# A change to a kernel

A Trainium2 kernel in raw Bass. Each change is traced through the code before it is run; then its result is given, and at the end why.

## The inputs

From the reference program:

~~~python
kernel_name = 'mk_sandwich_d2_jaxref_r8_a08c00'
~~~

The reference program's inputs, by name, type and shape:

~~~text
L0_attn_x: float32 [8, 512, 128]
L0_attn_qkv_w: float32 [384, 128]
L0_attn_qkv_b: float32 [384]
L0_attn_out_w: float32 [128, 128]
L0_attn_out_b: float32 [128]
L0_ffn_base_w: float32 [128, 128]
L0_ffn_base_b: float32 [128]
L0_ffn_lora_A: float32 [128, 8]
L0_ffn_lora_B: float32 [8, 8, 128]
L0_ffn_router_w: float32 [8, 128]
L0_ffn_router_b: float32 [8]
L1_attn_time_decay: float32 [128]
L1_attn_time_mix_k: float32 [1, 1, 128]
L1_attn_time_mix_v: float32 [1, 1, 128]
L1_attn_time_mix_r: float32 [1, 1, 128]
L1_attn_Wk: float32 [128, 128]
L1_attn_Wv: float32 [128, 128]
L1_attn_Wr: float32 [128, 128]
L1_attn_Wo: float32 [128, 128]
L1_attn_ln_g: float32 [128]
L1_attn_ln_b: float32 [128]
L1_ffn_W_gate: float32 [128, 8]
L1_ffn_W1: float32 [8, 128, 512]
L1_ffn_b1: float32 [8, 512]
L1_ffn_W2: float32 [8, 512, 128]
L1_ffn_b2: float32 [8, 128]
~~~

## The kernel

This version passes the check below. Parts that the changes do not touch are left out, as marked.

~~~python
from contextlib import ExitStack
import numpy as np
import concourse.bass as bass
from concourse import mybir
F32 = mybir.dt.float32
BF16 = mybir.dt.bfloat16
ALU = mybir.AluOpType
ACT = mybir.ActivationFunctionType
AX = mybir.AxisListType
P = 128
BATCH, SEQ, D = 8, 512, 128
NT = SEQ // P
HEADS, DH = 16, 8
HG = 4
GROUPS = HEADS // HG
EXPERTS, HID = 8, 512
HB = HID // P
RANK, LORA_E = 8, 8
LORA_SCALE = 16.0 / RANK
EPS = 1e-5
WKV_EPS = 1e-8
SLOTS = [(0, 0), (0, 1), (1, 0), (1, 1), (0, 2), (2, 0)]
BIAS_ROW = DH * len(SLOTS)
MAX_ROW = BIAS_ROW + 3 * NT
CONST_ROWS = 3 * NT + 2
UNITS = HEADS * NT
LEAD = 8
STEPS = GROUPS * NT
BANK_MAX = (0, 1)
BANK_EXP = (2, 3)
BANK_OUT = 4
BANK_A, BANK_B, BANK_C = 5, 6, 7
EARLY_STEPS = 2
FILL = """lora_t lora_route lora_logits lora_exp lora_outer lora_outer_t lora_mm lora_stats lora_res
    - - wkv_norm wkv_t wkv_mix1 wkv_k wkv_v wkv_scan wkv_gate wkv_out wkv_stats wkv_res
# ... lines 36 to 71 stand in the diff
                yield "score_max", n, u
                u += 1
                if u == HG * NT + LEAD // 2:
                    yield "max_t", n, 0
    yield "expert_sum", q, None
    finish = iter([(f, q, None) for f in FINISH])
    for s in range(EARLY_STEPS):
        for h4 in range(HG):
            yield "score", n, (s, h4)
            if h4 % 2 and (f := next(finish, None)):
                yield f
        yield from step_end(n, s)
def step_end(i, s):
    if s > 0:
        yield "weigh", i, s - 1
# ... lines 87 to 101 stand in the diff
        if u + 1 == HG * NT + LEAD // 2:
            yield "max_t", 0, 0
    for s in range(EARLY_STEPS):
# ... lines 105 to 110 stand in the diff
            pieces[name](seq, arg) if arg is not None else pieces[name](seq)
def rounds(eng, pieces):
    run_pieces(opening(), pieces)
    run_pieces(timeline(None, 0, 1), pieces)
    with eng.Fori(0, BATCH - 2) as q:
        run_pieces(timeline(q, q + 1, q + 2), pieces)
    run_pieces(timeline(BATCH - 2, BATCH - 1, None), pieces)
    run_pieces(timeline(BATCH - 1, None, None), pieces)
def at(b, k, of):
    return b * of + k
def layer_norms_attention_lora_wkv_moe_kernel(nc, t):
    ctx = ExitStack()
    with ctx:
# ... lines 124 to 127 left out
        ps = ctx.enter_context(nc.psum_tensor("ps", [P, 8, SEQ], F32))
        def bank4(n, w=D):
            return ps[:, n, 0:NT * w].rearrange("p (t w) -> p t w", t=NT)
        ident = sb("ident", [P, P])
        identb = sb("identb", [P, P], BF16)
        diag = sb("diag", [P, HEADS, P], BF16)
        wq, wk, wv, wo = (sb(n, [P, D]) for n in ("wq", "wk", "wv", "wo"))
        bq, bk = sb("bq", [P, 1]), sb("bk", [P, 1])
        bv, bo = sb("bv", [P, D]), sb("bo", [P, D])
# ... lines 137 to 139 left out
        lora_b = sb("lora_b", [P, D])
        decay, ln_g, ln_b = sb("decay", [P, 1]), sb("ln_g", [P, 1]), sb("ln_b", [P, 1])
# ... lines 142 to 145 left out
        w2 = sb("w2", [P, EXPERTS * HB, D])
        b1 = sb("b1", [P, EXPERTS * HB])
        neg_b1 = sb("neg_b1", [P, EXPERTS * HB])
        b2x3 = sb("b2x3", [3 * EXPERTS, D])
        pick = sb("pick", [P, EXPERTS, P], BF16)
        skip = sb("skip", [3 * EXPERTS, D])
        skip_rest = sb("skip_rest", [3 * EXPERTS, 2, D])
        skip_parts = sb("skip_parts", [P, 3, D], BF16)
        ones = sb("ones", [P, SEQ])
        td = sb("td", [P, 1])
        free_marks = sb("free_marks", [P, 4])
        td_row = sb("td_row", [P, SEQ])
        minus_half = sb("minus_half", [P, NT])
        eps = sb("eps", [P, NT])
        x_in = sb("x_in", [P, NT, D])
        x_skip = sb("x_skip", [P, NT, D])
        x_attn = sb("x_attn", [P, NT, D])
        x_res = sb("x_res", [P, NT, D])
# ... lines 164 to 169 left out
        h_t = {n: sb(f"h_t_{n}", [P, SEQ]) for n in ("a", "b", "d")}
        qk = [sb(f"qk{i}", [P, SEQ]) for i in range(2)]
        qk_rest = [sb(f"qk_rest{i}", [P, SEQ]) for i in range(2)]
        qk_parts = [sb(f"qk_parts{i}", [P, 3, SEQ], BF16) for i in range(2)]
        q_stack = sb("q_stack", [P, HEADS, SEQ], BF16)
        k_stack = sb("k_stack", [P, HEADS, SEQ], BF16)
        v_aug = sb("v_aug", [P, NT, HEADS, 32])
        maxima = sb("maxima", [P, 2, HG * NT])
# ... lines 178 to 185 stand in the diff
        heads_all_t = sb("heads_all_t", [P, SEQ])
        attn = sb("attn", [P, NT, D])
        logits = sb("logits", [P, NT, LORA_E])
        route_max = sb("route_max", [P, NT])
        shifted = sb("shifted", [P, NT, LORA_E])
        route_exp = sb("route_exp", [P, NT, LORA_E])
# ... lines 192 to 195 left out
        outer = sb("outer", [P, NT, P])
# ... lines 197 to 199 left out
        rstd12 = sb("rstd12", [P, NT])
# ... lines 201 to 213 left out
        gate_sh = sb("gate_sh", [P, NT, EXPERTS])
        gate_exp = sb("gate_exp", [P, NT, EXPERTS])
        gate_kept = sb("gate_kept", [P, NT, EXPERTS])
        gate_sum = sb("gate_sum", [P, NT])
        gate_inv = sb("gate_inv", [P, NT])
        share = sb("share", [P, NT, EXPERTS])
        share_rest = sb("share_rest", [P, NT, EXPERTS])
        share_parts = sb("share_parts", [P, NT, P], BF16)
# ... lines 222 to 231 stand in the diff
            s2_ready probs_done pv_done ov_done heads_t_s heads_mm inv_s heads_s heads_all_mm heads_all_s
            attn_mm attn_s
            ht_b_mm ht_b rm_mm logits_s rmax_s rshift_s rexp_s rsum_s rinv_s gating_s mid_s outer_s
            outer_mm outer_t_s lora_mm
            c_var1 c_vareps2 c_rstd2 xs_mm xs_s delta_s mix_s wkv_k_mm wkv_v_mm wkv_r_mm expk_s expr_s kv_s
            den_s num_s deneps_s denr_s winv_s wkv_s wkvo_mm
            ht_d_mm ht_d gate_mm gates_s top_s chosen_s gshift_s gexp_s gkept_s gsum_s ginv_s share_s
            shi_s srest_s smid_s slo_s share_mm share_t_s row_mm row_s z_mm hidden_s y_mm y_s yt_mm
# ... lines 240 to 252 stand in the diff
            (w_gate[:], t["w_gate"]), (b1[:], t["b1"]),
            (b2x3[0:8, :], t["b2"]), (b2x3[8:16, :], t["b2"]), (b2x3[16:24, :], t["b2"]),
            (pick[:], t["pick"]),
# ... lines 256 to 278 stand in the diff
            def loads_x(i, n=None):
                if i is not None:
                    if not isinstance(i, int) or i > 0:
                        sp.wait_ge(S["res_a"], at(i, 0, 1))
                    fetch(x_skip, i, "x_skip_loaded")
# ... lines 284 to 296 stand in the diff
                                     t["parts"][i, pair[i]].rearrange("(h d) n -> d h n", d=DH)
                                     ).then_inc(S["stacks_loaded"], 16)
                sp.dma_start(q_stack[MAX_ROW:MAX_ROW + 2, :, :], t["q_rows"][3 * NT:3 * NT + 2]
                             ).then_inc(S["stacks_loaded"], 16)
            def max_rows(b, g):
                dst = q_stack[:, HG * g:HG * g + HG, :]
                sp.wait_ge(S["max_lo_s"], at(b, g + 1, GROUPS))
                for k, src in ((0, max_hi), (1, max_lo)):
                    sp.dma_start(dst[MAX_ROW + k:MAX_ROW + k + 1].rearrange("p h (i c) -> p (h i) c", c=P),
                                 src[:, g % 2, :]).then_inc(S[f"mrow{g % 2}"], 16)
            def store(b):
# ... lines 308 to 330 stand in the diff
                                   ).then_inc(S[f"vareps_{n}"], 1)
                pool.wait_ge(S[f"vareps_{n}"], at(b, 1, 1))
                pool.tensor_tensor(rstd[n][:], var_eps[n][:], minus_half[:], ALU.pow
                                   ).then_inc(S[f"rstd_{n}"], 1)
            def rsqrt_twice(b):
                pool.wait_ge(S["rstd_c"], at(b, 1, 1))
                pool.tensor_tensor(var1[:], moments["c"][:, :, 1], rstd["c"][:], ALU.mult).then_inc(S["c_var1"], 1)
                pool.wait_ge(S["c_var1"], at(b, 1, 2))
                pool.tensor_tensor(var1[:], var1[:], rstd["c"][:], ALU.mult).then_inc(S["c_var1"], 1)
                pool.wait_ge(S["c_var1"], at(b, 2, 2))
                pool.tensor_tensor(var1[:], var1[:], eps[:], ALU.add).then_inc(S["c_vareps2"], 1)
                pool.wait_ge(S["c_vareps2"], at(b, 1, 1))
                pool.tensor_tensor(rstd2[:], var1[:], minus_half[:], ALU.pow).then_inc(S["c_rstd2"], 1)
                pool.wait_ge(S["c_rstd2"], at(b, 1, 2))
                pool.tensor_tensor(rstd12[:], rstd2[:], rstd["c"][:], ALU.mult).then_inc(S["c_rstd2"], 1)
            def split_rest(b):
                for i in range(2):
                    pool.wait_ge(S["qk_hi"], at(b, i + 1, 2))
                    pool.tensor_tensor(qk_rest[i][:], qk[i][:], qk_parts[i][:, 0, :], ALU.subtract
                                       ).then_inc(S["qk_rest1"], 1)
            def split_low(b):
                for i in range(2):
                    pool.wait_ge(S["qk_mid"], at(b, i + 1, 2))
# ... lines 354 to 358 left out
            rounds(pool, {
                "pre_stats": lambda b: rsqrt(b, "a"), "qk_hi": split_rest, "qk_mid": split_low,
                "attn_stats": lambda b: rsqrt(b, "ao"), "attn_res": lambda b: rsqrt(b, "b"),
                "lora_stats": lambda b: rsqrt(b, "bo"), "lora_res": lora_res,
                "wkv_stats": lambda b: rsqrt(b, "co"), "wkv_res": lambda b: rsqrt(b, "d"),
# ... lines 364 to 371 stand in the diff
                               ).then_inc(S[f"ht_{n}"], 1)
            def high(b):
                for i in range(2):
                    act.wait_ge(S["qk_scaled"], at(b, i + 1, 2))
                    act.activation(qk_parts[i][:, 0, :], qk[i][:], ACT.Copy).then_inc(S["qk_hi"], 1)
            def middle(b):
                for i in range(2):
                    act.wait_ge(S["qk_rest1"], at(b, i + 1, 2))
                    act.activation(qk_parts[i][:, 1, :], qk_rest[i][:], ACT.Copy).then_inc(S["qk_mid"], 1)
            def exps(b, where):
                s, h = where
                if s >= 2 and h == 0:
                    act.wait_ge(S["pv_done"], at(b, s - 1, STEPS))
# ... lines 385 to 388 left out
            def head_out(b, g):
                act.wait_ge(S["pv_done"], at(b, NT * (g + 1), STEPS))
                act.activation(heads_t[:], ps[:, BANK_OUT, :], ACT.Copy).then_inc(S["heads_t_s"], 1)
            def heads_transposed(b):
                act.wait_ge(S["heads_all_mm"], at(b, 1, 1))
                act.activation(heads_all_t[:], ps[:, BANK_A, :], ACT.Copy).then_inc(S["heads_all_s"], 1)
            def route_exps(b):
                act.wait_ge(S["rshift_s"], at(b, 1, 1))
                act.activation(route_exp[:], shifted[:], ACT.Exp).then_inc(S["rexp_s"], 1)
            def outer_transposed(b):
                act.wait_ge(S["outer_mm"], at(b, 1, 1))
                act.activation(outer_t[:], ps[:, BANK_C, :], ACT.Copy).then_inc(S["outer_t_s"], 1)
# ... lines 401 to 404 left out
            def exp_keys(b):
                act.wait_ge(S["wkv_k_mm"], at(b, 1, 1))
                act.activation(exp_k[:], ps[:, BANK_C, :], ACT.Exp).then_inc(S["expk_s"], 1)
            def exp_receptance(b):
                act.wait_ge(S["wkv_r_mm"], at(b, 1, 1))
                act.activation(exp_r[:], ps[:, BANK_C, :], ACT.Exp, scale=-1.0).then_inc(S["expr_s"], 1)
            def gate_exps(b):
                act.wait_ge(S["gshift_s"], at(b, 1, 1))
                act.activation(gate_exp[:], gate_sh[:], ACT.Exp).then_inc(S["gexp_s"], 1)
            def shares_transposed(b):
                act.wait_ge(S["share_mm"], at(b, 1, 1))
                act.activation(share_t[:], ps[:, BANK_B, :].bitcast(BF16)[:, 0:SEQ], ACT.Copy
                               ).then_inc(S["share_t_s"], 1)
            def share_rows(b, k):
                for e in ROWS_AT.get(k, ()):
# ... lines 420 to 430 stand in the diff
                "wkv_t": wkv_transposed, "wkv_k": exp_keys, "wkv_v": exp_receptance,
                "moe_t": lambda b: transposed(b, "d"), "moe_exp": gate_exps, "share_t": shares_transposed,
# ... lines 433 to 457 stand in the diff
            def score_max(b, u):
# ... lines 459 to 464 stand in the diff
                mm(bank, q_stack[:, h, i * P:(i + 1) * P], k_stack[:, h, :], stop=False)
                mm(bank[:, i * P:(i + 1) * P], identb[:], diag[:, h, :], start=False
                   ).then_inc(S["s1_ready"], 1)
            def max_transpose(b, g):
                pe.wait_ge(S["s1_used"], at(b, 2 + (g + 1) * HG * NT, UNITS))
                if g >= 2:
                    pe.wait_ge(S["heads_s"], at(b, g - 1, GROUPS))
                pe.transpose(ps[0:HG * NT, BANK_A, 0:P], maxima[:, g % 2, :], ident[:]).then_inc(S["max_mm"], 1)
            def score(b, where):
                s, h4 = where
# ... lines 475 to 479 left out
                if j == 0 and h4 == 0:
                    pe.wait_ge(S[f"mrow{g % 2}"], at(b, g // 2 + 1, GROUPS // 2) * 32)
# ... lines 482 to 486 left out
            def weigh_values(b, s):
                g, j = s // NT, s % NT
                pe.wait_ge(S["probs_done"], at(b, 2 + HG * (s + 1), UNITS))
                if j == 0 and g > 0:
                    pe.wait_ge(S["heads_t_s"], at(b, g, GROUPS))
# ... lines 492 to 494 left out
                last.then_inc(S["pv_done"], 1)
            def head_transpose(b, g):
                pe.wait_ge(S["heads_t_s"], at(b, g + 1, GROUPS))
                if g > 0:
                    pe.wait_ge(S["heads_s"], at(b, g, GROUPS))
                if g < GROUPS - 1:
                    pe.wait_ge(S["max_lo_s"], at(b, g + 2, GROUPS))
# ... lines 502 to 504 left out
            def heads_all(b):
                pe.wait_ge(S["heads_s"], at(b, GROUPS, GROUPS))
# ... lines 507 to 510 left out
            def project_out(b):
# ... lines 512 to 514 left out
                last.then_inc(S["attn_mm"], 1)
# ... lines 516 to 532 left out
            def wkv_keys(b):
                pe.wait_ge(S["mix_s"], at(b, 1, 3))
                mm(ps[:, BANK_C, :], wkk[:], mixed[0][:]).then_inc(S["wkv_k_mm"], 1)
            def wkv_values(b):
                pe.wait_ge(S["mix_s"], at(b, 2, 3))
                mm(ps[:, BANK_B, :], wkv_[:], mixed[1][:]).then_inc(S["wkv_v_mm"], 1)
                pe.wait_ge(S["mix_s"], at(b, 3, 3))
                pe.wait_ge(S["expk_s"], at(b, 1, 1))
                mm(ps[:, BANK_C, :], wkr[:], mixed[2][:]).then_inc(S["wkv_r_mm"], 1)
# ... lines 542 to 551 left out
            def share_transpose(b):
# ... lines 553 to 555 left out
                for i in range(NT):
                    last = pe.transpose(shares[:, i * P:(i + 1) * P], share_parts[:, i, :], identb[:])
                last.then_inc(S["share_mm"], 1)
            def down(b, n):
                pe.wait_ge(S["hidden_s"], at(b, n + 1, UNITS_E))
                return mm(ps[:, BANK_OUT, :], w2[:, n, :], hidden[:, n % 2, :], start=False, stop=(n == UNITS_E - 1))
            def expert_block(b, n):
                for e in ROWS_AT.get(n, ()):
                    if e == 0:
# ... lines 565 to 576 stand in the diff
                    down(b, n - 1)
            def expert_sum(b):
                down(b, UNITS_E - 1).then_inc(S["y_mm"], 1)
            def expert_sum_transpose(b):
                pe.wait_ge(S["y_s"], at(b, 1, 1))
# ... lines 582 to 589 stand in the diff
                "lora_t": lambda b: transposes(b, "b", BANK_B, "ht_b_mm"), "lora_route": route,
                "lora_outer_t": outer_transpose, "lora_mm": lora_out,
                "wkv_t": lambda b: transposes(b, "c", BANK_B, "xs_mm"), "wkv_k": wkv_keys, "wkv_v": wkv_values,
                "wkv_out": wkv_out,
                "moe_t": lambda b: transposes(b, "d", BANK_C, "ht_d_mm"), "moe_gate": gate, "share_t": share_transpose,
# ... lines 595 to 633 stand in the diff
                last.then_inc(S[f"moments_{n}"], 1)
            def normalize(b, n, src, scale=None, ready=None):
                if ready is None:
                    scale = rstd[n]
                    dve.wait_ge(S[f"rstd_{n}"], at(b, 1, 1))
                else:
                    dve.wait_ge(*ready)
                for i in range(NT):
                    last = dve.tensor_scalar(normed[n][:, i, :], src[:, i, :], moments[n][:, i, 0:1],
                                             scale[:, i:i + 1], ALU.subtract, ALU.mult)
                last.then_inc(S[f"normed_{n}"], 1)
            def add_residual(b, n, base, out, done):
                dve.wait_ge(S[f"normed_{n}"], at(b, 1, 1))
                dve.tensor_tensor(out[:], base[:], normed[n][:], ALU.add).then_inc(S[done], 1)
# ... lines 648 to 658 stand in the diff
                                             ps[:, BANK_MAX[0], i * D:(i + 1) * D].rearrange("p (h d) -> p h d", d=DH),
                                             bv[:].rearrange("p (h d) -> p h d", d=DH), ALU.add)
                last.then_inc(S["v_done"], 1)
            def row_max(b, u):
                g = u // (HG * NT)
                dve.wait_ge(S["s1_ready"], at(b, u + 1, UNITS))
                dve.tensor_reduce(maxima[:, g % 2, u % (HG * NT):u % (HG * NT) + 1], ps[:, BANK_MAX[u % 2], :],
                                  AX.X, ALU.max).then_inc(S["s1_used"], 1)
            def max_parts(b, g):
                src = ps[0:HG * NT, BANK_A, 0:P]
                dve.wait_ge(S["max_mm"], at(b, g + 1, GROUPS))
                if g >= 2:
                    dve.wait_ge(S[f"mrow{g % 2}"], at(b, g // 2, GROUPS // 2) * 32)
                dve.tensor_scalar(max_hi[:, g % 2, :], src, -1.0, None, ALU.mult).then_inc(S["max_hi_s"], 1)
                dve.wait_ge(S["max_hi_s"], at(b, g + 1, GROUPS))
                dve.scalar_tensor_tensor(max_lo[:, g % 2, :], src, -1.0, max_hi[:, g % 2, :], ALU.mult, ALU.subtract
                                         ).then_inc(S["max_lo_s"], 1)
            def head_norm(b, g):
                cols = bank4(BANK_A).rearrange("p t (h c) -> p t h c", c=32)
                dve.wait_ge(S["heads_mm"], at(b, g + 1, GROUPS))
                dve.reciprocal(inv_sum[:], cols[:, :, :, DH]).then_inc(S["inv_s"], 1)
                dve.wait_ge(S["inv_s"], at(b, g + 1, GROUPS))
# ... lines 681 to 683 left out
            def step_max(b, where):
                s, h4 = where
# ... lines 686 to 688 left out
            def attn_stats(b):
                dve.wait_ge(S["attn_mm"], at(b, 1, 1))
# ... lines 691 to 695 left out
            def attn_res(b):
                normalize(b, "ao", attn)
                dve.wait_ge(S["x_skip_loaded"], at(b, 1, 1) * 16)
                add_residual(b, "ao", x_skip, x_attn, "res_a")
                norm_stats(b, "b", x_attn)
            def route_logits(b):
# ... lines 702 to 706 left out
                dve.tensor_scalar(mid[:], rm[:, :, LORA_E:], LORA_SCALE, None, ALU.mult).then_inc(S["mid_s"], 1)
# ... lines 708 to 710 left out
                dve.tensor_tensor(shifted[:], logits[:], route_max[:].unsqueeze(2).to_broadcast([P, NT, LORA_E]),
                                  ALU.subtract).then_inc(S["rshift_s"], 1)
            def route_outer(b):
                dve.wait_ge(S["rexp_s"], at(b, 1, 1))
                dve.tensor_reduce(route_sum[:], route_exp[:], AX.X, ALU.add).then_inc(S["rsum_s"], 1)
# ... lines 716 to 718 left out
                dve.tensor_tensor(gating[:], route_exp[:], route_inv[:].unsqueeze(2).to_broadcast([P, NT, LORA_E]),
                                  ALU.mult).then_inc(S["gating_s"], 1)
                dve.wait_ge(S["gating_s"], at(b, 1, 1))
                products = outer[:, :, 0:LORA_E * RANK].rearrange("p t (e r) -> p t e r", r=RANK)
                dve.tensor_tensor(products, gating[:].unsqueeze(3).to_broadcast([P, NT, LORA_E, RANK]),
                                  mid[:].unsqueeze(2).to_broadcast([P, NT, LORA_E, RANK]), ALU.mult
                                  ).then_inc(S["outer_s"], 1)
            def lora_stats(b):
                dve.wait_ge(S["lora_mm"], at(b, 1, 1))
# ... lines 728 to 735 stand in the diff
                dve.tensor_tensor(delta[:], x, last_x, ALU.subtract).then_inc(S["delta_s"], 1)
                dve.wait_ge(S["delta_s"], at(b, 1, 1))
                mix(0, mix_k)
            def mix(i, m):
                    dve.scalar_tensor_tensor(mixed[i][:], delta[:], m[:], last_x, ALU.mult, ALU.add
# ... lines 741 to 744 left out
            def wkv_scan(b):
                dve.wait_ge(S["expk_s"], at(b, 1, 1))
                dve.wait_ge(S["wkv_v_mm"], at(b, 1, 1))
                dve.tensor_tensor_scan(den[:], td_row[:], exp_k[:], 0.0, ALU.mult, ALU.add).then_inc(S["den_s"], 1)
                dve.tensor_tensor(kv[:], ps[:, BANK_B, :], exp_k[:], ALU.mult).then_inc(S["kv_s"], 1)
                dve.wait_ge(S["kv_s"], at(b, 1, 1))
                dve.tensor_tensor_scan(num[:], td_row[:], kv[:], 0.0, ALU.mult, ALU.add).then_inc(S["num_s"], 1)
                dve.wait_ge(S["den_s"], at(b, 1, 1))
                dve.tensor_scalar(den_eps[:], den[:], WKV_EPS, None, ALU.add).then_inc(S["deneps_s"], 1)
            def wkv_gate(b):
                dve.wait_ge(S["expr_s"], at(b, 1, 1))
                dve.wait_ge(S["deneps_s"], at(b, 1, 1))
                dve.scalar_tensor_tensor(den[:], exp_r[:], 1.0, den_eps[:], ALU.add, ALU.mult).then_inc(S["denr_s"], 1)
# ... lines 758 to 761 left out
                dve.tensor_tensor(wkv[:], num[:], den_eps[:], ALU.mult).then_inc(S["wkv_s"], 1)
            def wkv_stats(b):
                dve.wait_ge(S["wkvo_mm"], at(b, 1, 1))
# ... lines 765 to 778 stand in the diff
                last.then_inc(S["top_s"], 1)
                dve.wait_ge(S["top_s"], at(b, 1, 1))
                dve.tensor_tensor(gate_sh[:], gates[:], top[:, :, 0:1].to_broadcast(wide), ALU.subtract
# ... lines 782 to 784 left out
            def gate_share(b):
                dve.wait_ge(S["gexp_s"], at(b, 1, 1))
                dve.wait_ge(S["chosen_s"], at(b, 1, 1))
                dve.tensor_tensor(gate_kept[:], gate_exp[:], chosen[:], ALU.mult).then_inc(S["gkept_s"], 1)
                dve.wait_ge(S["gkept_s"], at(b, 1, 1))
                dve.tensor_reduce(gate_sum[:], gate_kept[:], AX.X, ALU.add).then_inc(S["gsum_s"], 1)
# ... lines 791 to 800 left out
                dve.tensor_tensor(share_rest[:], share[:], part[0], ALU.subtract).then_inc(S["srest_s"], 1)
# ... lines 802 to 804 left out
                dve.tensor_tensor(part[2], share_rest[:], part[1], ALU.subtract).then_inc(S["slo_s"], 1)
            def hidden_block(b, n):
                e = n // HB
                dve.wait_ge(S["z_mm"], at(b, n + 1, UNITS_E))
                dve.wait_ge(S["row_s"], at(b, e + 1, EXPERTS))
                dve.scalar_tensor_tensor(hidden[:, n % 2, :], ps[:, BANK_EXP[n % 2], :], neg_b1[:, n:n + 1],
                                         share_row[:, e % 2, :], ALU.max, ALU.mult).then_inc(S["hidden_s"], 1)
            def moe_stats(b):
                dve.wait_ge(S["yt_mm"], at(b, 1, 1))
                norm_stats(b, "do", bank4(BANK_A))
# ... lines 815 to 834 stand in the diff
    def bits(v):
        return (np.ascontiguousarray(v, dtype=np.float32).view(np.uint32) >> 16).astype(np.uint16)
    slopes = 0.5 ** np.arange(HEADS, dtype=np.float64)
    pos = np.arange(P)
    dist = -np.abs(pos[:, None] - pos[None, :])
    diag = bits(dist[:, None, :] * slopes[None, :, None])
    block, inner = np.arange(SEQ) // P, np.arange(SEQ) % P
    q_rows = np.zeros((CONST_ROWS, HEADS, SEQ))
    k_rows = np.zeros((CONST_ROWS, HEADS, SEQ))
    for r in range(NT):
        q_rows[r] = np.sign(block - r)
        k_rows[r] = slopes[:, None] * (inner * (block == r))
# ... lines 847 to 851 left out
    pick = np.zeros((P, EXPERTS, P))
# ... lines 853 to 892 left out
~~~

## The check

Each version is built for the chip and then run in the instruction-level simulator with its race detector on. The run must end, and the outputs must be finite and agree with the reference within bounds. A version can fail by a data race, a semaphore race, a deadlock, NaN or inf, wrong values, a read of memory that it has not written, or a refusal by the build. The simulator fills memory that was never written with NaN and refuses most reads of bytes that still belong to an earlier tile.

## Change 1, to the kernel above

~~~diff
--- before.py
+++ after.py
@@ -36,36 +36,40 @@
     - moe_norm moe_t moe_gate moe_top moe_exp moe_share""".split()
 FINISH = ["moe_sum_t", "moe_sum_stats", "moe_res"]
 UNITS_E = EXPERTS * HB
-BESIDE = {0: (("qk_mm", "n"), ("head_norm3", "i")), 1: (("qk_scale", "n"), ("v_mm", "n")),
-          2: (("qk_hi", "n"), ("v_bias", "n"), ("heads_t", "i")), 3: (("attn_mm", "i"),),
-          4: (("qk_mid", "n"), ("attn_stats", "i")), 6: (("attn_res", "i"), ("stacks", "n")),
-          8: (("lora_norm", "i"),)}
+BESIDE = {2: (("head_norm3", "i"),), 3: (("heads_t", "i"),), 4: (("attn_mm", "i"),), 5: (("attn_stats", "i"),),
+          7: (("attn_res", "i"),), 9: (("lora_norm", "i"),)}
+PREPARE = {15: ("pre_stats",), 17: ("pre_norm",), 18: ("pre_t",), 19: ("qk_mm",), 20: ("qk_scale",),
+           21: ("v_mm", "qk_hi"), 23: ("qk_mid",), 25: ("store_parts",)}
 ROWS_AT = {0: (0,), **{HB * e - 3: (e,) for e in range(1, EXPERTS)}}
-FIRST_MAX = 13
+LAST_FROM = 10
+FIRST_MAX = 7
 def timeline(q, i, n):
     seq = {"q": q, "i": i, "n": n}
     yield "loads", i, n
-    slots = [(f, q, None) for f in FILL]
-    slots[25] = [slots[25], ("pre_stats", n, None)]
-    slots[27] = [slots[27], ("pre_norm", n, None)]
-    slots = iter(slots)
+    started = UNITS_E - LAST_FROM if i is None else 0
+    slots = iter([[(f if k >= started else "-", q, None)] + [(p, n, None) for p in PREPARE.get(k, ())] for k, f in enumerate(FILL)])
     for s in range(EARLY_STEPS, STEPS):
         for h4 in range(HG):
             yield "score", i, (s, h4)
             if h4 % 2:
-                f = next(slots)
-                yield from f if isinstance(f, list) else [f]
+                yield from next(slots)
+            if h4 == 1 and s % NT == 1 and s > NT:
+                yield "head_t", i, s // NT - 1
         yield from step_end(i, s)
+    yield "share_t", q, None
     yield "weigh", i, STEPS - 1
+    yield "stacks", n, None
     yield "head_out", i, GROUPS - 1
-    yield "pre_t", n, None
-    yield "share_t", q, None
-    yield "head_t", i, GROUPS - 1
+    yield "v_bias", n, None
     u = 0
     for k in range(UNITS_E):
         yield "expert", q, k
+        if k == 1:
+            yield "head_t", i, GROUPS - 1
         for name, who in BESIDE.get(k, ()):
             yield name, seq[who], None
+        if n is None and i is not None and k >= LAST_FROM:
+            yield FILL[k - LAST_FROM], i, None
         if k >= FIRST_MAX:
             left = HG * NT + LEAD - u
             for _ in range(min(left, 2 if left > UNITS_E - k else 1)):
@@ -87,15 +91,12 @@
     if s % NT == 0 and s > 0:
         yield "head_out", i, s // NT - 1
     if s % NT == 1 and s > NT:
-        yield "head_t", i, s // NT - 1
-    if s % NT == 2:
-        if s > NT:
-            yield "head_norm", i, s // NT - 1
-        if s // NT + 1 < GROUPS:
-            yield "max_t", i, s // NT + 1
+        yield "head_norm", i, s // NT - 1
+    if s % NT == 2 and s // NT + 1 < GROUPS:
+        yield "max_t", i, s // NT + 1
 def opening():
     for name in ("first_load", "pre_stats", "pre_norm", "pre_t", "qk_mm", "qk_scale", "v_mm", "qk_hi", "v_bias", "qk_mid",
-                 "stacks"):
+                 "store_parts", "stacks"):
         yield name, 0, None
     for u in range(HG * NT + LEAD):
         yield "score_max", 0, u
@@ -105,6 +106,9 @@
         for h4 in range(HG):
             yield "score", 0, (s, h4)
         yield from step_end(0, s)
+    yield "tables", 0, None
+def row_bank(b):
+    return BANK_MAX[0] if isinstance(b, int) and b >= BATCH - 2 else BANK_C
 def run_pieces(order, pieces):
     for name, seq, arg in order:
         if seq is not None and name in pieces:
@@ -178,8 +182,6 @@
         max_hi = sb("max_hi", [HG * NT, 2, P], BF16)
         max_lo = sb("max_lo", [HG * NT, 2, P], BF16)
         probs = sb("probs", [P, 2, HG, SEQ])
-        b1_col = probs[:, 0, :, :].rearrange("p h n -> p (h n)")[:, 0:EXPERTS * HB * 3 * EXPERTS].rearrange(
-            "p (n c) -> p n c", c=3 * EXPERTS)
         heads_t = sb("heads_t", [P, SEQ])
         inv_sum = sb("inv_sum", [P, NT, HG])
         heads = sb("heads", [P, NT, HEADS, DH])
@@ -222,10 +224,12 @@
         share_t = sb("share_t", [P, SEQ], BF16)
         share_row = sb("share_row", [P, 2, SEQ])
         hidden = sb("hidden", [P, 2, SEQ])
+        b1_col = hidden[:].rearrange("p k n -> p (k n)")[:, 0:UNITS_E * 3 * EXPERTS].rearrange(
+            "p (n c) -> p n c", c=3 * EXPERTS)
         moe_t = sb("moe_t", [P, SEQ])
         result = sb("result", [P, NT, D])
         names = [f"{a}_{n}" for n in LN for a in ("stats", "moments", "vareps", "rstd", "normed")]
-        names += """loaded cleared consts_ready skip_mm x_skip_loaded skip_sum skip_hi skip_rest skip_done td_done
+        names += """loaded_pre loaded_attn loaded cleared_stacks pool_consts cleared consts_ready skip_mm x_skip_loaded skip_sum skip_hi skip_rest skip_done td_done
             x_loaded out_stored res_a res_b res_c res_d
             ht_a_mm ht_a qk_mm v_mm qk_scaled qk_hi qk_rest1 qk_mid qk_lo v_done parts_stored
             stacks_loaded s1_ready s1_used max_mm max_hi_s max_lo_s mrow0 mrow1
@@ -240,13 +244,17 @@
             """.split()
         S = {n: sem(n) for n in names}
         block = ctx.enter_context(nc.Block())
+        loads_pre = [(ident[:], t["ident"]), (wq[:], t["wq"]), (wk[:], t["wk"]), (wv[:], t["wv"]),
+                     (bq[:], t["bq"]), (bk[:], t["bk"]), (bv[:], t["bv"].partition_broadcast(P))]
+        loads_attn = [
+            (q_stack[BIAS_ROW:BIAS_ROW + CONST_ROWS, :, :], t["q_rows"]),
+            (k_stack[BIAS_ROW:BIAS_ROW + CONST_ROWS, :, :], t["k_rows"]),
+            (identb[:], t["identb"]), (diag[:], t["diag"])]
         loads = [
-            (ident[:], t["ident"]), (identb[:], t["identb"]), (diag[:], t["diag"]),
-            (wq[:], t["wq"]), (wk[:], t["wk"]), (wv[:], t["wv"]), (wo[:], t["wo"]),
-            (bq[:], t["bq"]), (bk[:], t["bk"]),
-            (bv[:], t["bv"].partition_broadcast(P)), (bo[:], t["bo"].partition_broadcast(P)),
+            (wo[:], t["wo"]), (bo[:], t["bo"].partition_broadcast(P)),
             (w_rm[:, 0:LORA_E], t["route_w"]), (w_rm[:, LORA_E:], t["lora_a"]),
             (b_route[:], t["route_b"].partition_broadcast(P)), (w_base[:], t["base_w"]),
+            (lora_b[0:LORA_E * RANK, :], t["lora_b"]), (lora_b[LORA_E * RANK:LORA_E * RANK + 1, :], t["base_b"]),
             (decay[:], t["decay"]), (ln_g[:], t["ln_g"]), (ln_b[:], t["ln_b"]),
             (mix_k[:], t["mix_k"]), (mix_v[:], t["mix_v"]), (mix_r[:], t["mix_r"]),
             (wkk[:], t["wkk"]), (wkv_[:], t["wkv"]), (wkr[:], t["wkr"]), (wko[:], t["wko"]),
@@ -256,23 +264,12 @@
             (w1[:], t["w1"].rearrange("e d h -> d e h")),
             (w2[:], t["w2"].rearrange("e (n p) d -> p (e n) d", p=P)),
         ]
-        late_loads = [
-            (q_stack[BIAS_ROW:BIAS_ROW + CONST_ROWS, :, :], t["q_rows"]),
-            (k_stack[BIAS_ROW:BIAS_ROW + CONST_ROWS, :, :], t["k_rows"]),
-            (lora_b[0:LORA_E * RANK, :], t["lora_b"]), (lora_b[LORA_E * RANK:LORA_E * RANK + 1, :], t["base_b"]),
-        ]
-        LOADED = 16 * (len(loads) + len(late_loads))
+        LOADED_PRE, LOADED_ATTN, LOADED = (16 * len(x) for x in (loads_pre, loads_attn, loads))
         SLOT_DMAS = 2 * len(SLOTS) + 1
-        CLEARS = 2
         def unit(u):
             return u // (HG * NT), u // NT % HG + u // (HG * NT) * HG, u % NT
         @block.sync
         def _(sp):
-            for dst, src in loads:
-                sp.dma_start(dst, src).then_inc(S["loaded"], 16)
-            sp.wait_ge(S["cleared"], CLEARS)
-            for dst, src in late_loads:
-                sp.dma_start(dst, src).then_inc(S["loaded"], 16)
             def fetch(dst, b, done):
                 sp.dma_start(dst[:], t["x"][bass.ds(b, 1), :, :].rearrange("o (t p) d -> p (o t) d", p=P)
                              ).then_inc(S[done], 16)
@@ -284,13 +281,16 @@
                 if n is not None:
                     sp.wait_ge(S["normed_a"], at(n, 0, 1))
                     fetch(x_in, n, "x_loaded")
-            def build_stacks(b):
+            def store_parts(b):
                 for i, n in ((0, 1), (1, 2)):
                     sp.wait_ge(S["qk_lo"], at(b, n, 2))
                     sp.wait_ge(S["qk_mid"], at(b, n, 2))
                     sp.dma_start(t["parts"][i].rearrange("k p n -> p k n"), qk_parts[i][:]
                                  ).then_inc(S["parts_stored"], 16)
+            def build_stacks(b):
                 sp.wait_ge(S["parts_stored"], at(b, 1, 1) * 32)
+                if not isinstance(b, int) or b > 0:
+                    sp.wait_ge(S["pv_done"], at(b - 1, STEPS, STEPS))
                 for s, pair in enumerate(SLOTS):
                     for i, stack in ((0, q_stack), (1, k_stack)):
                         sp.dma_start(stack[DH * s:DH * s + DH, :, :],
@@ -308,23 +308,31 @@
                 sp.wait_ge(S["res_d"], at(b, 1, 1))
                 sp.dma_start(t["out"][bass.ds(b, 1), :, :].rearrange("o (t p) d -> p (o t) d", p=P), result[:]
                              ).then_inc(S["out_stored"], 16)
-            rounds(sp, {"first_load": lambda b: fetch(x_in, b, "x_loaded"), "loads": loads_x,
-                        "stacks": build_stacks, "max_t": max_rows, "moe_res": store})
+            def first_loads(b):
+                fetch(x_in, b, "x_loaded")
+                for dst, src in loads_pre:
+                    sp.dma_start(dst, src).then_inc(S["loaded_pre"], 16)
+                sp.wait_ge(S["cleared_stacks"], 2)
+                for dst, src in loads_attn:
+                    sp.dma_start(dst, src).then_inc(S["loaded_attn"], 16)
+                for dst, src in loads:
+                    sp.dma_start(dst, src).then_inc(S["loaded"], 16)
+            rounds(sp, {"first_load": first_loads, "loads": loads_x,
+                        "store_parts": store_parts, "stacks": build_stacks, "max_t": max_rows, "moe_res": store})
             sp.wait_ge(S["out_stored"], 16 * (BATCH + 1))
         @block.gpsimd
         def _(pool):
-            pool.memset(q_stack[:], 0.0)
-            pool.memset(k_stack[:], 0.0)
-            pool.memset(lora_b[:], 0.0).then_inc(S["cleared"], 1)
+            pool.memset(eps[:], EPS)
+            pool.memset(minus_half[:], -0.5).then_inc(S["pool_consts"], 1)
+            pool.memset(lora_b[:], 0.0)
+            pool.memset(k_stack[:].bitcast(mybir.dt.uint32), 0).then_inc(S["cleared_stacks"], 1)
             pool.memset(v_aug[:], 0.0)
             pool.memset(share_parts[:], 0.0)
             pool.memset(outer[:], 0.0)
             pool.memset(skip_parts[:], 0.0)
             pool.memset(b1_col, 0.0)
-            pool.memset(minus_half[:], -0.5)
-            pool.memset(eps[:], EPS)
             pool.memset(xs_t[:, 0:1], 0.0).then_inc(S["cleared"], 1)
-            pool.wait_ge(S["cleared"], 2)
+            pool.wait_ge(S["pool_consts"], 1)
             def rsqrt(b, n):
                 pool.wait_ge(S[f"moments_{n}"], at(b, 1, 1))
                 pool.tensor_tensor(var_eps[n][:], moments[n][:, :, 1], eps[:], ALU.add
@@ -364,8 +372,6 @@
                 "moe_sum_stats": lambda b: rsqrt(b, "do")})
         @block.scalar
         def _(act):
-            act.wait_ge(S["loaded"], LOADED)
-            act.activation(td[:], decay[:], ACT.Exp).then_inc(S["td_done"], 1)
             def transposed(b, n):
                 act.wait_ge(S[f"ht_{n}_mm"], at(b, 1, 1))
                 act.activation(h_t[n][:], ps[:, {"a": BANK_MAX[0], "b": BANK_B, "d": BANK_C}[n], :], ACT.Copy
@@ -420,11 +426,15 @@
                     act.wait_ge(S["row_mm"], at(b, e + 1, EXPERTS))
                     if e >= 2:
                         act.wait_ge(S["hidden_s"], at(b, HB * (e - 1), UNITS_E))
-                    act.activation(share_row[:, e % 2, :], ps[:, BANK_C, :], ACT.Copy).then_inc(S["row_s"], 1)
+                    act.activation(share_row[:, e % 2, :], ps[:, row_bank(b), :], ACT.Copy).then_inc(S["row_s"], 1)
             def expert_sum(b):
                 act.wait_ge(S["y_mm"], at(b, 1, 1))
                 act.activation(moe_t[:], ps[:, BANK_OUT, :], ACT.Copy).then_inc(S["y_s"], 1)
+            def tables(b):
+                act.wait_ge(S["loaded"], LOADED)
+                act.activation(td[:], decay[:], ACT.Exp).then_inc(S["td_done"], 1)
             rounds(act, {
+                "tables": tables,
                 "pre_t": lambda b: transposed(b, "a"), "qk_hi": high, "qk_mid": middle, "score": exps,
                 "head_out": head_out, "heads_t": heads_transposed,
                 "lora_t": lambda b: transposed(b, "b"), "lora_exp": route_exps, "lora_outer_t": outer_transposed,
@@ -433,25 +443,30 @@
                 "expert": share_rows, "expert_sum": expert_sum})
         @block.tensor
         def _(pe):
-            pe.wait_ge(S["loaded"], LOADED)
-            pe.wait_ge(S["cleared"], 2)
             def mm(out, lhs, rhs, start=True, stop=True, **kw):
                 return pe.matmul(out, lhs, rhs, start=start, stop=stop, skip_group_check=True, **kw)
-            pe.wait_ge(S["consts_ready"], 1)
-            for n in range(EXPERTS * HB):
-                last = mm(ps[0:3 * EXPERTS, BANK_A, 0:D], b1_col[:, n, :], w2[:, n, :],
-                          start=(n == 0), stop=(n == EXPERTS * HB - 1))
-            last.then_inc(S["skip_mm"], 1)
+            def tables(b):
+                pe.wait_ge(S["loaded"], LOADED)
+                pe.wait_ge(S["consts_ready"], 1)
+                for n in range(EXPERTS * HB):
+                    last = mm(ps[0:3 * EXPERTS, BANK_B, 0:D], b1_col[:, n, :], w2[:, n, :],
+                              start=(n == 0), stop=(n == EXPERTS * HB - 1))
+                last.then_inc(S["skip_mm"], 1)
             def transposes(b, n, bank, done):
+                if isinstance(b, int) and b == 0:
+                    pe.wait_ge(S["loaded_pre"], LOADED_PRE)
                 pe.wait_ge(S[f"normed_{n}"], at(b, 1, 1))
                 for i in range(NT):
                     last = pe.transpose(ps[:, bank, i * P:(i + 1) * P], normed[n][:, i, :], ident[:])
                 last.then_inc(S[done], 1)
             def project(b):
                 pe.wait_ge(S["ht_a"], at(b, 1, 1))
-                mm(ps[:, BANK_B, :], wq[:], h_t["a"][:]).then_inc(S["qk_mm"], 1)
-                mm(ps[:, BANK_MAX[1], :], wk[:], h_t["a"][:]).then_inc(S["qk_mm"], 1)
+                if not isinstance(b, int) or b > 0:
+                    pe.wait_ge(S["max_lo_s"], at(b - 1, GROUPS, GROUPS))
+                mm(ps[:, BANK_MAX[1], :], wq[:], h_t["a"][:]).then_inc(S["qk_mm"], 1)
+                mm(ps[:, BANK_A, :], wk[:], h_t["a"][:]).then_inc(S["qk_mm"], 1)
             def project_values(b):
+                pe.wait_ge(S["qk_scaled"], at(b, 2, 2))
                 for i in range(NT):
                     last = mm(ps[:, BANK_MAX[0], i * D:(i + 1) * D], h_t["a"][:, i * P:(i + 1) * P], wv[:])
                 last.then_inc(S["v_mm"], 1)
@@ -459,6 +474,8 @@
                 _, h, i = unit(u)
                 bank = ps[:, BANK_MAX[u % 2], :]
                 if u == 0:
+                    if isinstance(b, int) and b == 0:
+                        pe.wait_ge(S["loaded_attn"], LOADED_ATTN)
                     pe.wait_ge(S["stacks_loaded"], at(b, 1, 1) * 16 * SLOT_DMAS)
                     pe.wait_ge(S["v_done"], at(b, 1, 1))
                 pe.wait_ge(S["s1_used"], at(b, u + 1, UNITS))
@@ -565,12 +582,14 @@
                         pe.wait_ge(S["share_t_s"], at(b, 1, 1))
                     else:
                         pe.wait_ge(S["row_s"], at(b, e, EXPERTS))
-                    mm(ps[:, BANK_C, :], pick[:, e, :], share_t[:]).then_inc(S["row_mm"], 1)
+                    mm(ps[:, row_bank(b), :], pick[:, e, :], share_t[:]).then_inc(S["row_mm"], 1)
                 if n >= 2:
                     pe.wait_ge(S["hidden_s"], at(b, n - 1, UNITS_E))
                 e, k = n // HB, n % HB
                 mm(ps[:, BANK_EXP[n % 2], :], w1[:, e, k * P:(k + 1) * P], h_t["d"][:]).then_inc(S["z_mm"], 1)
                 if n == 0:
+                    if not isinstance(b, int) or b < BATCH - 1:
+                        pe.wait_ge(S["heads_t_s"], at(b + 1, GROUPS, GROUPS))
                     for k in range(3):
                         mm(ps[:, BANK_OUT, :], skip_parts[:, k, :], share_t[:], start=(k == 0), stop=False)
                 else:
@@ -582,8 +601,8 @@
                 for i in range(NT):
                     last = pe.transpose(ps[:, BANK_A, i * P:(i + 1) * P], moe_t[:, i * P:(i + 1) * P], ident[:])
                 last.then_inc(S["yt_mm"], 1)
-            pe.wait_ge(S["skip_done"], 1)
             rounds(pe, {
+                "tables": tables,
                 "pre_t": lambda b: transposes(b, "a", BANK_MAX[0], "ht_a_mm"), "qk_mm": project, "v_mm": project_values,
                 "score_max": score_max, "max_t": max_transpose, "score": score, "weigh": weigh_values,
                 "head_t": head_transpose, "heads_t": heads_all, "attn_mm": project_out,
@@ -595,39 +614,43 @@
                 "expert": expert_block, "expert_sum": expert_sum, "moe_sum_t": expert_sum_transpose})
         @block.vector
         def _(dve):
-            dve.wait_ge(S["loaded"], LOADED)
-            dve.wait_ge(S["cleared"], 2)
-            dve.memset(ones[:], 1.0)
-            dve.memset(v_aug[:, :, :, DH:DH + 1], 1.0)
-            dve.memset(outer[:, :, LORA_E * RANK:LORA_E * RANK + 1], 1.0)
-            dve.tensor_scalar(neg_b1[:], b1[:], -1.0, None, ALU.mult)
-            for k in range(3):
-                for e in range(EXPERTS):
-                    last = dve.tensor_copy(b1_col[:, e * HB:(e + 1) * HB, k * EXPERTS + e], b1[:, e * HB:(e + 1) * HB])
-            last.then_inc(S["consts_ready"], 1)
-            dve.wait_ge(S["consts_ready"], 1)
-            dve.wait_ge(S["td_done"], 1)
-            dve.tensor_scalar(td_row[:], ones[:], td[:], None, ALU.mult).then_inc(S["consts_ready"], 1)
-            dve.wait_ge(S["skip_mm"], 1)
-            R = 3 * EXPERTS
-            dve.tensor_tensor(skip[:], ps[0:R, BANK_A, 0:D], b2x3[:], ALU.add).then_inc(S["skip_sum"], 1)
-            dve.wait_ge(S["skip_sum"], 1)
-            dve.tensor_copy(skip_parts[0:R, 0, :], skip[:]).then_inc(S["skip_hi"], 1)
-            dve.wait_ge(S["skip_hi"], 1)
-            dve.tensor_tensor(skip_rest[:, 0, :], skip[:], skip_parts[0:R, 0, :], ALU.subtract).then_inc(S["skip_rest"], 1)
-            dve.wait_ge(S["skip_rest"], 1)
-            dve.tensor_copy(skip_parts[0:R, 1, :], skip_rest[:, 0, :]).then_inc(S["skip_hi"], 1)
-            dve.wait_ge(S["skip_hi"], 2)
-            dve.tensor_tensor(skip_parts[0:R, 2, :], skip_rest[:, 0, :], skip_parts[0:R, 1, :], ALU.subtract
-                              ).then_inc(S["skip_done"], 1)
+            dve.memset(q_stack[:].bitcast(mybir.dt.uint32), 0).then_inc(S["cleared_stacks"], 1)
+            def tables(b):
+                dve.wait_ge(S["loaded"], LOADED)
+                dve.wait_ge(S["cleared"], 1)
+                dve.memset(ones[:], 1.0)
+                dve.memset(outer[:, :, LORA_E * RANK:LORA_E * RANK + 1], 1.0)
+                dve.tensor_scalar(neg_b1[:], b1[:], -1.0, None, ALU.mult)
+                for k in range(3):
+                    for e in range(EXPERTS):
+                        last = dve.tensor_copy(b1_col[:, e * HB:(e + 1) * HB, k * EXPERTS + e], b1[:, e * HB:(e + 1) * HB])
+                last.then_inc(S["consts_ready"], 1)
+                dve.wait_ge(S["consts_ready"], 1)
+                dve.wait_ge(S["td_done"], 1)
+                dve.tensor_scalar(td_row[:], ones[:], td[:], None, ALU.mult).then_inc(S["consts_ready"], 1)
+                dve.wait_ge(S["skip_mm"], 1)
+                R = 3 * EXPERTS
+                dve.tensor_tensor(skip[:], ps[0:R, BANK_B, 0:D], b2x3[:], ALU.add).then_inc(S["skip_sum"], 1)
+                dve.wait_ge(S["skip_sum"], 1)
+                dve.tensor_copy(skip_parts[0:R, 0, :], skip[:]).then_inc(S["skip_hi"], 1)
+                dve.wait_ge(S["skip_hi"], 1)
+                dve.tensor_tensor(skip_rest[:, 0, :], skip[:], skip_parts[0:R, 0, :], ALU.subtract
+                                  ).then_inc(S["skip_rest"], 1)
+                dve.wait_ge(S["skip_rest"], 1)
+                dve.tensor_copy(skip_parts[0:R, 1, :], skip_rest[:, 0, :]).then_inc(S["skip_hi"], 1)
+                dve.wait_ge(S["skip_hi"], 2)
+                dve.tensor_tensor(skip_parts[0:R, 2, :], skip_rest[:, 0, :], skip_parts[0:R, 1, :], ALU.subtract
+                                  ).then_inc(S["skip_done"], 1)
             dve.memset(maxima[:], 0.0).then_inc(S["s1_used"], 2)
             dve.memset(free_marks[:, 0:1], 1.0).then_inc(S["probs_done"], 2)
             dve.memset(free_marks[:, 2:3], 1.0).then_inc(S["out_stored"], 16)
+            def residual(b):
+                return x_in if isinstance(b, int) and b == BATCH - 1 else x_res
             def norm_stats(b, n, src):
                 for i in range(NT):
                     last = dve.bn_stats(stats[n][:, i, :], src[:, i, :])
                 last.then_inc(S[f"stats_{n}"], 1)
-                dve.wait_ge(S["loaded"], LOADED)
+                dve.wait_ge(S["loaded_pre"], LOADED_PRE)
                 dve.wait_ge(S[f"stats_{n}"], at(b, 1, 1))
                 for i in range(NT):
                     last = dve.bn_aggr(moments[n][:, i, :], stats[n][:, i, :])
@@ -648,11 +671,16 @@
                 dve.wait_ge(S[done], at(b, 1, 1))
             def scale_qk(b):
                 dve.wait_ge(S["qk_mm"], at(b, 1, 2))
-                dve.tensor_scalar(qk[0][:], ps[:, BANK_B, :], bq[:], float(DH) ** -0.5, ALU.add, ALU.mult
+                dve.tensor_scalar(qk[0][:], ps[:, BANK_MAX[1], :], bq[:], float(DH) ** -0.5, ALU.add, ALU.mult
                                   ).then_inc(S["qk_scaled"], 1)
                 dve.wait_ge(S["qk_mm"], at(b, 2, 2))
-                dve.tensor_scalar(qk[1][:], ps[:, BANK_MAX[1], :], bk[:], None, ALU.add).then_inc(S["qk_scaled"], 1)
+                dve.tensor_scalar(qk[1][:], ps[:, BANK_A, :], bk[:], None, ALU.add).then_inc(S["qk_scaled"], 1)
             def bias_values(b):
+                if isinstance(b, int) and b == 0:
+                    dve.wait_ge(S["cleared"], 1)
+                    dve.memset(v_aug[:, :, :, DH:DH + 1], 1.0)
+                else:
+                    dve.wait_ge(S["pv_done"], at(b - 1, STEPS, STEPS))
                 dve.wait_ge(S["v_mm"], at(b, 1, 1))
                 for i in range(NT):
                     last = dve.tensor_tensor(v_aug[:, i, :, 0:DH],
@@ -728,8 +756,8 @@
                 norm_stats(b, "bo", bank4(BANK_B))
             def lora_res(b):
                 normalize(b, "bo", bank4(BANK_B))
-                add_residual(b, "bo", x_attn, x_res, "res_b")
-                norm_stats(b, "c", x_res)
+                add_residual(b, "bo", x_attn, residual(b), "res_b")
+                norm_stats(b, "c", residual(b))
             last_x, x = xs_t[:, 0:SEQ], xs_t[:, 1:]
             def wkv_mix(b):
                 dve.wait_ge(S["xs_s"], at(b, 1, 1))
@@ -765,14 +793,14 @@
                 norm_stats(b, "co", bank4(BANK_B))
             def wkv_res(b):
                 normalize(b, "co", bank4(BANK_B))
-                add_residual(b, "co", x_res, x_res, "res_c")
-                norm_stats(b, "d", x_res)
+                add_residual(b, "co", residual(b), residual(b), "res_c")
+                norm_stats(b, "d", residual(b))
             wide = [P, NT, EXPERTS]
             def gate_top(b):
                 dve.wait_ge(S["gate_mm"], at(b, 1, 1))
                 dve.tensor_copy(gates[:], ps[:, BANK_B, 0:NT * EXPERTS].rearrange("p (t e) -> p t e", t=NT)
                                 ).then_inc(S["gates_s"], 1)
-                dve.wait_ge(S["loaded"], LOADED)
+                dve.wait_ge(S["loaded_pre"], LOADED_PRE)
                 dve.wait_ge(S["gates_s"], at(b, 1, 1))
                 for i in range(NT):
                     last = dve.max(top[:, i, :], gates[:, i, :])
@@ -815,20 +843,21 @@
             def moe_res(b):
                 normalize(b, "do", bank4(BANK_A))
                 dve.wait_ge(S["out_stored"], at(b, 1, 1) * 16)
-                add_residual(b, "do", x_res, result, "res_d")
+                add_residual(b, "do", residual(b), result, "res_d")
             def pre_stats(b):
                 dve.wait_ge(S["x_loaded"], at(b, 1, 1) * 16)
                 norm_stats(b, "a", x_in)
             rounds(dve, {
+                "tables": tables,
                 "pre_stats": pre_stats, "pre_norm": lambda b: normalize(b, "a", x_in), "qk_scale": scale_qk,
                 "v_bias": bias_values, "score_max": row_max, "score": step_max, "max_t": max_parts,
                 "head_norm": head_norm, "head_norm3": lambda b: head_norm(b, GROUPS - 1),
                 "attn_stats": attn_stats, "attn_res": attn_res, "lora_norm": lambda b: normalize(b, "b", x_attn),
                 "lora_logits": route_logits, "lora_outer": route_outer, "lora_stats": lora_stats, "lora_res": lora_res,
-                "wkv_norm": lambda b: normalize(b, "c", x_res, rstd12, (S["c_rstd2"], at(b, 2, 2))),
+                "wkv_norm": lambda b: normalize(b, "c", residual(b), rstd12, (S["c_rstd2"], at(b, 2, 2))),
                 "wkv_mix1": wkv_mix, "wkv_k": wkv_mix2, "wkv_scan": wkv_scan, "wkv_gate": wkv_gate,
                 "wkv_stats": wkv_stats, "wkv_res": wkv_res,
-                "moe_norm": lambda b: normalize(b, "d", x_res), "moe_top": gate_top, "moe_share": gate_share,
+                "moe_norm": lambda b: normalize(b, "d", residual(b)), "moe_top": gate_top, "moe_share": gate_share,
                 "expert": hidden_block, "moe_sum_stats": moe_stats, "moe_res": moe_res})
 _OUT = (BATCH, SEQ, D)
 def shape_constants():
~~~

### Trace

1. Hunks in order.
- Schedule: `BESIDE` shrinks, `PREPARE` moves the next batch's preparation into FILL slots 15–25, `LAST_FROM`, `FIRST_MAX = 7`; `share_t`, `stacks`, `v_bias`, `head_t` move.
- `step_end`: `head_norm` at s%4==1. `opening`: `store_parts`, `tables` last. `row_bank`.
- `b1_col` aliases `hidden` in place of `probs`.
- New semaphores `loaded_pre`, `loaded_attn`, `cleared_stacks`, `pool_consts`; loads split in three.
- SP: `store_parts`, `build_stacks` with a `pv_done` wait, `first_loads`.
- Pool: memsets reordered, `k_stack` cleared as uint32.
- ACT, PE, DVE: `tables` pieces; q/k banks BANK_MAX[1] and BANK_A; the PE `skip_done` and `cleared` waits go.
- DVE: `q_stack` memset, the `v_aug` ones column in `bias_values`, `residual(b)`.

2. `cleared_stacks`. DVE increments 1 (`q_stack` memset), Pool increments 1 (`k_stack` memset). `sp.wait_ge(S["cleared_stacks"], 2)` needs both, so only one pair of increments meets it. The bitcast of [128,16,512] bf16 gives 256 words per innermost run, a whole number, in SBUF, legal for both engines.

3. `lora_b`. `pool.memset(lora_b[:], 0.0)` now carries no increment; the DMA into `lora_b` in `loads` follows the wait on `cleared_stacks`, raised by the next Pool memset. Does that order them? The passing version ordered its `q_stack` and `k_stack` memsets by an increment on a later memset only, which is precedent and not proof. The Trainium skill page "GPSIMD Engine Reference" says an instruction completes when writes are drained on all eight cores, and that each core takes its share of N+1 after finishing its share of N. Both memsets span 128 partitions, so completion of the second follows the first on every core.

4. `eps`, `minus_half`: `pool.wait_ge(S["pool_consts"], 1)` precedes every `rsqrt`, by the same per-core order.

5. The new memset in `bias_values(0)`. `dve.wait_ge(S["cleared"], 1)` puts it after Pool's `v_aug` clear (`cleared` now totals 1). It writes column DH; the adds write columns 0:DH, which are disjoint. The readers wait on `v_done` through `score_max` u=0, raised by the last of four later DVE operations. `ones` is read after `consts_ready` 1, with many DVE operations between.

6. First-use loads. `transposes` for b=0 waits on `loaded_pre` = 7×16 = 112, covering `ident`, `wq`, `wk`, `wv` on PE. DVE waits on it in `norm_stats` before `bq`, `bk`, `bv` are used. `score_max` u=0 waits on `loaded_attn` = 64. Each wait is for the full count. `tables` waits on `loaded` on ACT, PE and DVE at the end of `opening`, before `wo`, `bo` and the rest are used.

7. `q_stack` constant rows. BIAS_ROW = 48, MAX_ROW = 60, CONST_ROWS = 14, so `loads_attn` writes rows 48:62. `build_stacks` also issues `q_stack[MAX_ROW:MAX_ROW + 2]` ← `q_rows[12:14]`, rows 60:62. Is anything ordering these two DMA writes for b=0? In `build_stacks(0)` SP waits only on `parts_stored` ≥ 32 (the `pv_done` wait is skipped). That chain runs back through `qk_lo`, `qk_mid`, `qk_hi`, `qk_scaled`, `qk_mm`, `ht_a`, `ht_a_mm`, `normed_a`.

8. What that chain has waited on. PE: `loaded_pre`, `normed_a`, `ht_a`; its `loaded` wait has moved into `tables`, and the `loaded_attn` wait sits in `score_max`, after `stacks`. DVE: `x_loaded`, `loaded_pre`, `rstd_a`. ACT: its opening `loaded` wait was removed. Pool: `pool_consts`, moments. No engine in the chain waits on `loaded_attn`, and `first_loads` issues those DMAs after the `loaded_pre` ones, so `loaded_pre` cannot cover them.

9. Could the queue order them? Both DMAs are issued from SP. The Trainium skill page "DMA: Bandwidth & Descriptors" states that a later descriptor may finish writing before an earlier one, that completion is not FIFO per issuing engine, and that only the completion semaphore orders DMAs. In the passing version the constant rows counted in `loaded`, which PE and DVE waited for before any work, so the rewrite came after them. That edge is now gone: two DMA writes hit `q_stack` partitions 60–61, all 16×512 elements, with no semaphore between. The values are identical, yet the accesses are unordered, and the missing edge does not depend on the schedule. The slot DMAs write rows 0:48 and do not overlap. `max_rows(0, 0)` follows `max_lo_s`, which lies after `score_max` and so after `loaded_attn`.

10. `b1_col` in `hidden`: 32×24 = 768 ≤ 1024 columns. Pool clears it, DVE fills after `cleared`, PE reads after `consts_ready` 1. DVE waits on `skip_mm` in `tables` long before the first `hidden_block`, which closes the reuse.

11. The removed `skip_done` wait. PE reads `skip_parts` in `expert_block(0, 0)` after `share_t_s`, which follows `share_mm`; the waits of `share_transpose` are left out. Earlier PE waits on DVE semaphores raised after `tables` (for example `heads_s`) come behind the last `skip_parts` write in DVE's queue.

12. Steady state. 14 steps × 2 = 28 slots; FILL holds 9+2+10+1+6 = 28. `build_stacks(n)` waits on `pv_done` = 16n, raised by `weigh` of step 15, which is yielded just before `stacks`. `bias_values` waits for the same count before rewriting `v_aug`. `skip_parts` matmuls into BANK_OUT wait on `heads_t_s` = 4(b+1)+4, the copy of `head_out` for i. `project` at slot 19 (s=11, h4=3) waits on `max_lo_s` of group 3, produced at `step_end` s=10. Maxima: 24 units from k=7 over 25 trips, one each.

13. Bank reuse in `PREPARE`. `pre_t` writes BANK_MAX[0] at s=11; whether `step_max` still uses the max banks then is in lines left out. K sits in BANK_A from s=11; `head_t` for group 2 at s=13 waits on `heads_s`, `max_lo_s` and `heads_t_s`, and `project_values` at slot 21 has made PE wait on `qk_scaled` 2, which closes that overwrite.

14. Last rounds. For q=6, i=7, FILL runs from k=10 on banks B and C, while `row_bank` sends rows to bank 0; `started` = 22 skips those in the final round. `residual(7)` = `x_in` keeps `x_res` for batch 6. These come late in the run, and several of their waits are left out.

15. Weighing. The unordered double write of step 9 falls in the opening of batch 0 and rests on printed lines only. It precedes any possible fault in the steady or last rounds. No deadlock or illegal operand appears ahead of it. The expected first failure is a data race on `q_stack` rows 60:62 between the `loads_attn` DMA and the reset DMA of `build_stacks(0)`.

Verdict before the run: it fails with a data race (chance of passing: 17 in 100).

### Result

The version passed the check.

## Why change 1 passed

A near version failed with a data race:

~~~text
PsumBankConflict: PSUM bank conflict (core 0): Activation READ(ps) and the earlier PE WRITE(ps) both use PSUM bank 4, partitions 0-31, and nothing orders them: the earlier instruction is PE instruction #794 and engine Activation is only synchronized with PE instructions through #789.
Prior Instruction I-2595 :  PE Matmult out=[dt.float32@ps_set+2048:[[4096, 128], [1, 512]]] in=[dt.bfloat16@share_t_set:[[512, 128], [1, 512]], dt.bfloat16@skip_parts_set+256:[[384, 128], [1, 128]]] start_tensor_calc=False stop_tensor_calc=False tile_size=(128, 128) tile_position=(0, 0) 
[cut]
~~~

From that version to this one:

~~~diff
--- before.py
+++ after.py
@@ -589,4 +589,6 @@
                 mm(ps[:, BANK_EXP[n % 2], :], w1[:, e, k * P:(k + 1) * P], h_t["d"][:]).then_inc(S["z_mm"], 1)
                 if n == 0:
+                    if not isinstance(b, int) or b < BATCH - 1:
+                        pe.wait_ge(S["heads_t_s"], at(b + 1, GROUPS, GROUPS))
                     for k in range(3):
                         mm(ps[:, BANK_OUT, :], skip_parts[:, k, :], share_t[:], start=(k == 0), stop=False)
~~~

The riskiest place is PSUM bank 4 (`BANK_OUT`). ACT copies it out in `head_out(i, 3)`, and `expert_block(q, 0)` then overwrites it with the three `skip_parts` matmuls. In the passing kernel `head_t` for group 3 came before expert 0, and its `heads_t_s` wait held PE back. The change moves `head_t` to `k == 1`, and `pe.wait_ge(S["heads_t_s"], at(b + 1, GROUPS, GROUPS))` restores the order.

The near version lacks that wait. Its message names a bank 4 matmul on `share_t` and `skip_parts_set+256`, the third part. From #789 to #794 is five instructions, which fits the `pick` matmul, the `w1` matmul and three skip matmuls after the last `weigh`. The ACT read is likely the `heads_t` copy. The message gives the rule: accesses by two engines to one bank in the same 32 partitions (here bank 4, partitions 0-31) need an ordering.

The double write of `q_stack` rows 60:62 is likely ordered by `sp.wait_ge(S["parts_stored"], at(b, 1, 1) * 32)`. The Trainium skill page "DMA: Bandwidth & Descriptors" states that an engine consumes its ring in order, and that its semaphore increment lands only after all its earlier writes. Both `store_parts` DMAs span 128 partitions, so they use all 16 engines, and SP issues them after `loads_attn`. The pass does not show which ordering the race detector used. On the chip: not run.

The trace in hindsight. Step 9 went wrong: "That edge is now gone: two DMA writes hit `q_stack` partitions 60–61 ... with no semaphore between." It assumed that only a wait on `loaded_attn` or `loaded` could order the two writes.

Step 7 had quoted the `parts_stored` wait but followed only its compute chain. It never asked what the completion of those two DMAs implies. They are issued on SP after `first_loads` and move `qk_parts[i][:]`, 128 partitions on 16 engines, and the wait is for the full 32. The page that step 9 cited also describes the strongly ordered increment, and its example against FIFO completion is a later DMA on a single engine.

Step 15's "unordered double write" falls with step 9. Step 12 listed the `heads_t_s` wait with the right count but did not note that it replaces the wait lost with the moved `head_t`. The other counts hold, and no second fault was named.

To carry over. Before calling two DMA writes from one queue unordered, look at every DMA whose full completion the issuer waits for between them, and count the engines it uses. When a piece moves later in a schedule, check which PSUM bank reuse its waits were guarding.
